# A change to a kernel

A Trainium2 kernel in raw Bass. Each change is traced through the code before it is run; then its result is given, and at the end why.

## The inputs

From the reference program:

~~~python
kernel_name = 'mk_adaln_ffn_d1_seqx_r8_59cd53'
~~~

The reference program's inputs, by name, type and shape:

~~~text
x: float32 [8, 128, 512]
itok_B_0_23: int32 [8]
L0_cond_W: float32 [512, 512]
L0_cond_b: float32 [512]
L0_cond_lora_As: float32 [32, 512, 16]
L0_cond_lora_Bs: float32 [32, 16, 512]
L0_ffn_W_base: float32 [512, 512]
L0_ffn_b_base: float32 [512]
L0_ffn_W_router: float32 [8, 512]
L0_ffn_A: float32 [8, 16, 512]
L0_ffn_B: float32 [8, 512, 16]
~~~

## The kernel

This version passes the check below.

~~~python
from contextlib import ExitStack
import concourse.bass as bass
from concourse import mybir
F32 = mybir.dt.float32
F32R = mybir.dt.float32r
BF16 = mybir.dt.bfloat16
I32 = mybir.dt.int32
U32 = mybir.dt.uint32
ALU = mybir.AluOpType
ACT = mybir.ActivationFunctionType
P = 128
D = 512
KB = D // P
NB = 8
R = 16
NE = 8
SLOTS = 32
IDLE = 28
SCALING = 2.0
WC = D + NE + NE * R
PAIRS = NB // 2
PT = 2 * P
AHEAD = 4
HP = P // 2
CH = D + WC
CB = CH + 4
QP = HP // 2
NC = (P - 6 * R) // 2
NT = NE + NE * R
QB = 280
QA = D - QB
WA = NT + QA
COLS = [slice(0, QB), slice(QB, WC)]
W0_PIECES = [slice(D // 2, D), slice(0, D // 2), slice(D, D + QB), slice(D + QB, CB)]
HSTEP = P + R
LROW, HROW, CROW = 2 * R, 4 * R, 6 * R
GK = CROW + 2 * NC
AW = R + WA + R
T0 = 512 - P
PARTS = [(b, s) for b in range(NB - 2) for s in range(2)] + [(NB - 2, 1), (NB - 2, 0), (NB - 1, 0), (NB - 1, 1)]
def nth(b, s):
    return PARTS.index((b, s)) + 1
def build(nc, x, xn_in, w, tbl, idx, bbase, bt, out):
    with ExitStack() as ctx:
        def sb(name, shape, dt=F32):
            return ctx.enter_context(nc.sbuf_tensor(name, shape, dt))
        def sem(name):
            return ctx.enter_context(nc.semaphore(name))
        wt = sb("wt", [P, KB, CB])
        xt = sb("xt", [P, PAIRS, KB, PT])
        xn = sb("xn", [P, NB, D])
        ab = sb("ab", [P, NB, 2, KB, R])
        btt = sb("btt", [P, D])
        idx_sb = sb("idx_sb", [1, NB], I32)
        wt_hi = sb("wt_hi", [P, KB, CH], F32R)
        wt_lo = sb("wt_lo", [P, KB, CH], F32R)
        x_hi = sb("x_hi", [P, PAIRS, KB, PT], F32R)
        x_lo = sb("x_lo", [P, PAIRS, KB, PT], F32R)
        as_hl = sb("as_hl", [P, NB, KB, 2, R], F32R)
        bs_hi = sb("bs_hi", [P, KB, NB, R], F32R)
        bs_lo = sb("bs_lo", [P, KB, NB, R], F32R)
        bt_hi = sb("bt_hi", [P, D], F32R)
        bt_lo = sb("bt_lo", [P, D], F32R)
        am = sb("am", [P, KB, 2, AW], F32R)
        bm = sb("bm", [P, KB, 2, QB], F32R)
        g_hl = sb("g_hl", [P, 2, WC], F32R)
        g_st = sb("g_st", [P, PAIRS, WC], F32R)
        bsum = sb("bsum", [P, WC])
        bb = sb("bb", [HP, WC])
        c_hl = sb("c_hl", [NC, 2, WC], F32R)
        h_stack = sb("h_stack", [P, PAIRS, 2 * HSTEP])
        h_t = sb("h_t", [P, PAIRS, 2, P], F32R)
        top = sb("top", [P, PAIRS, 2, 8])
        top_at = sb("top_at", [P, PAIRS, 2, 8], U32)
        onehot = sb("onehot", [P, PAIRS, 2, 2, NE])
        diff = sb("diff", [P, PAIRS, 2, 2])
        wk = sb("wk", [P, PAIRS, 2, 2])
        whot = sb("whot", [P, PAIRS, 2, 2, NE])
        we = sb("we", [P, PAIRS, 2, NE])
        hw = sb("hw", [P, PAIRS, 2, P])
        hw_flat = hw[:].rearrange("p a t c -> p (a t c)")
        upper, moved = hw_flat[0:HP, 0:WC], hw_flat[0:NC, 0:WC]
        hw_hi = sb("hw_hi", [P, NB, P], F32R)
        hw_lo = sb("hw_lo", [P, NB, P], F32R)
        ident = sb("ident", [P, P])
        iota = sb("iota", [P, NE])
        ps = ctx.enter_context(nc.psum_tensor("ps", [P, 8, 512], F32))
        G_BANK = 0
        def first_a(p):
            return 0 if p % 2 else 2
        def first_b(p):
            return 6 if p % 2 else 4
        def a_bank(b):
            return ps[:, first_a(b // 2) + b % 2, :]
        def b_bank(b):
            return ps[:, first_b(b // 2) + b % 2, :]
        def x_rounded(p, n):
            return 2 * p + n + 1
        def rt_at(b):
            return 0 if b % 2 else R
        def a_scratch(p):
            n = first_a(p)
            return ps[:, n:n + 2, T0:]
        def b_scratch(p):
            n = first_b(p)
            return ps[:, n:n + 2, T0:]
        def across(p, even, odd, width):
            at = first_a(p) * 512 + even
            step = 512 + odd - even
            flat = ps[:].rearrange("p b c -> p (b c)")
            return flat[:, at:at + 2 * step].rearrange("p (t c) -> p t c", t=2)[:, :, 0:width]
        w0_in = [sem(f"w0_in{n}") for n in range(len(W0_PIECES))]
        w_in = [sem(f"w_in{k}") for k in range(KB)]
        w1_rest_in = sem("w1_rest_in")
        idx_in = sem("idx_in")
        ab_in = sem("ab_in")
        x_in = [sem(f"x_in{p}") for p in range(PAIRS)]
        xn_in_done = [sem(f"xn_in{p}") for p in range(PAIRS)]
        bt_in = sem("bt_in")
        bbase_in = sem("bbase_in")
        const = sem("const")
        id_zero = sem("id_zero")
        w0_hi_done = sem("w0_hi_done")
        w0_first_done = sem("w0_first_done")
        b0_hi_done = sem("b0_hi_done")
        w1_hi_done = sem("w1_hi_done")
        w_hi_done = sem("w_hi_done")
        wc_hi_done = sem("wc_hi_done")
        w_lo_done = sem("w_lo_done")
        wc_lo_done = sem("wc_lo_done")
        ab_hi_done = sem("ab_hi_done")
        bs_lo_done = sem("bs_lo_done")
        as_lo_done = sem("as_lo_done")
        bt_hi_done = sem("bt_hi_done")
        bt_lo_done = sem("bt_lo_done")
        x_hi_done = sem("x_hi_done")
        x_lo_done = sem("x_lo_done")
        m_done = sem("m_done")
        m_hi_done = sem("m_hi_done")
        m_lo_done = sem("m_lo_done")
        bsum_first = sem("bsum_first")
        bsum_done = sem("bsum_done")
        upper_done = sem("upper_done")
        halves_done = sem("halves_done")
        quarter_done = sem("quarter_done")
        moved_in = sem("moved_in")
        folded = sem("folded")
        g_done = sem("g_done")
        g_hi_done = sem("g_hi_done")
        g_lo_done = sem("g_lo_done")
        c_hi_done = sem("c_hi_done")
        c_lo_done = sem("c_lo_done")
        gst_in = [sem(f"gst_in{p}") for p in range(PAIRS)]
        cst_in = sem("cst_in")
        as_put = sem("as_put")
        a_done = sem("a_done")
        stack_done = sem("stack_done")
        ht_ps = sem("ht_ps")
        ht_done = sem("ht_done")
        ht_lo_done = sem("ht_lo_done")
        slot_done = sem("slot_done")
        diff_done = sem("diff_done")
        share_done = sem("share_done")
        hw_done = sem("hw_done")
        hwt_ps = sem("hwt_ps")
        hw_hi_done = sem("hw_hi_done")
        hw_lo_done = sem("hw_lo_done")
        dve_step = sem("dve_step")
        f_done = sem("f_done")
        out_ready = sem("out_ready")
        out_written = sem("out_written")
        block = ctx.enter_context(nc.Block())
        @block.sync
        def _(sp):
            for n in (0, 1):
                sp.dma_start(wt[:, 0, W0_PIECES[n]], w[:, 0, W0_PIECES[n]]).then_inc(w0_in[n], 16)
            sp.dma_start(wt[:, 1, D:CB], w[:, 1, D:CB]).then_inc(w_in[1], 16)
            sp.dma_start(wt[:, 1, 0:D], w[:, 1, 0:D]).then_inc(w1_rest_in, 16)
            for k in range(2, KB):
                sp.dma_start(wt[:, k, :], w[:, k, :]).then_inc(w_in[k], 16)
            sp.dma_start(xt[:, 0], x[:, 0]).then_inc(x_in[0], 16)
            sp.wait_ge(idx_in, 16)
            _, slots = nc.values_load_multi_w_load_instructions(
                idx_sb[0:1, :], engines=[mybir.EngineType.SP], min_val=0, max_val=SLOTS - 1)
            for b, slot in enumerate(slots):
                sp.dma_start(ab[:, b].rearrange("p c k r -> p (c k r)"),
                             tbl[bass.ds(slot, 1)].rearrange("s p n -> (s p) n")).then_inc(ab_in, 16)
            sp.dma_start(bb[QP:HP], bbase).then_inc(bbase_in, 16)
            sp.wait_ge(ab_in, 16 * NB)
            sp.dma_start(xt[:, 1], x[:, 1]).then_inc(x_in[1], 16)
            sp.dma_start(btt[:], bt).then_inc(bt_in, 16)
            for p in range(2, PAIRS):
                sp.dma_start(xt[:, p], x[:, p]).then_inc(x_in[p], 16)
            sp.wait_ge(quarter_done, 2)
            sp.dma_start(moved, bsum[NC:QP]).then_inc(moved_in, 16)
            for p in range(PAIRS):
                rows = slice(2 * R * p, 2 * R * (p + 1))
                if p == 0:
                    sp.wait_ge(g_hi_done, 2)
                sp.dma_start(g_st[0:LROW, p, :].bitcast(F32),
                             g_hl[rows, 0, :].bitcast(F32)).then_inc(gst_in[p], 16)
                sp.dma_start(g_st[HROW:CROW, p, :].bitcast(F32),
                             g_hl[rows, 0, :].bitcast(F32)).then_inc(gst_in[p], 16)
                if p == 0:
                    sp.wait_ge(g_lo_done, 2)
                sp.dma_start(g_st[LROW:HROW, p, :].bitcast(F32),
                             g_hl[rows, 1, :].bitcast(F32)).then_inc(gst_in[p], 16)
                if p == 0:
                    for i, ready in enumerate((c_hi_done, c_lo_done)):
                        sp.wait_ge(ready, 1)
                        sp.dma_start(g_st[CROW + i * NC:CROW + (i + 1) * NC, 0, :].bitcast(F32),
                                     c_hl[:, i, :].bitcast(F32)).then_inc(gst_in[0], 16)
                    for i in range(2):
                        sp.dma_start(g_st[CROW + i * NC:CROW + (i + 1) * NC, 1:PAIRS, :].bitcast(F32),
                                     c_hl[:, i:i + 1, :].bitcast(F32).to_broadcast([NC, PAIRS - 1, WC])
                                     ).then_inc(cst_in, 16)
            for p in range(PAIRS):
                sp.dma_start(xn[:, 2 * p:2 * p + 2, :],
                             xn_in[2 * p:2 * p + 2].rearrange("b p c -> p b c")).then_inc(xn_in_done[p], 16)
            for b in range(NB - 2):
                sp.wait_ge(out_ready, nth(b, 1))
                sp.dma_start(out[b], xn[:, b, :]).then_inc(out_written, 16)
            sp.wait_ge(out_ready, nth(NB - 2, 0))
            sp.dma_start(out[NB - 2], xn[:, NB - 2, :]).then_inc(out_written, 16)
            sp.wait_ge(out_ready, nth(NB - 1, 0))
            sp.dma_start(out[NB - 1, :, 0:QB], xn[:, NB - 1, 0:QB]).then_inc(out_written, 16)
            sp.wait_ge(out_ready, nth(NB - 1, 1))
            sp.dma_start(out[NB - 1, :, QB:D], xn[:, NB - 1, QB:D]).then_inc(out_written, 16)
            sp.wait_ge(out_written, 16 * (NB + 1))
        @block.gpsimd
        def _(pool):
            nc.gpsimd.memset(ident[:], 0.0).then_inc(id_zero, 1)
            nc.gpsimd.memset(h_stack[:], 0.0).then_inc(id_zero, 1)
            pool.wait_ge(id_zero, 2)
            nc.gpsimd.affine_select(out=ident[:], in_=ident[:], compare_op=ALU.not_equal, fill=1.0, base=0,
                                    pattern=[[-1, P]], channel_multiplier=1).then_inc(const, 1)
            for t in range(2):
                nc.gpsimd.memset(h_stack[:, :, t * P + CROW:t * P + GK], 1.0 / SCALING).then_inc(const, 1)
            nc.gpsimd.iota(iota[:], pattern=[[1, NE]], base=0, channel_multiplier=0,
                           allow_small_or_imprecise_dtypes=True).then_inc(const, 1)
            def x_split(p, n):
                pool.wait_ge(x_hi_done, x_rounded(p, n))
                k = slice(2 * n, 2 * n + 2)
                nc.gpsimd.tensor_tensor(x_lo[:, p, k, :], xt[:, p, k, :], x_hi[:, p, k, :].bitcast(F32),
                                        ALU.subtract).then_inc(x_lo_done, 1)
            def put_adapter(b):
                if b >= 2:
                    pool.wait_ge(a_done, b - 1)
                at = AW - R if b % 2 else 0
                nc.gpsimd.tensor_copy(am[:, :, :, at:at + R], as_hl[:, b].bitcast(F32)).then_inc(as_put, 1)
            pool.wait_ge(bs_lo_done, 1)
            pool.wait_ge(ab_hi_done, 2)
            nc.gpsimd.tensor_tensor(as_hl[:, :, :, 1, :], ab[:, :, 0], as_hl[:, :, :, 0, :].bitcast(F32),
                                    ALU.subtract).then_inc(as_lo_done, 1)
            pool.wait_ge(as_lo_done, 1)
            put_adapter(0)
            put_adapter(1)
            for p in range(2):
                for n in range(2):
                    x_split(p, n)
            put_adapter(2)
            x_split(2, 0)
            put_adapter(3)
            x_split(2, 1)
            put_adapter(4)
            x_split(3, 0)
            put_adapter(5)
            x_split(3, 1)
            put_adapter(6)
            put_adapter(7)
        @block.scalar
        def _(act):
            def hi(dst, src):
                return nc.scalar.activation(dst, src, ACT.Copy)
            for n in (2, 3):
                act.dma_start(wt[:, 0, W0_PIECES[n]], w[:, 0, W0_PIECES[n]]).then_inc(w0_in[n], 16)
            act.dma_start(idx_sb[:], idx).then_inc(idx_in, 16)
            act.wait_ge(w0_in[0], 16)
            for i in (2, 3):
                c = slice(i * P, (i + 1) * P)
                hi(wt_hi[:, 0, c], wt[:, 0, c]).then_inc(w0_hi_done, 1)
            act.wait_ge(w0_in[3], 16)
            hi(wt_hi[:, 0, D + QB:CH], wt[:, 0, D + QB:CH]).then_inc(wc_hi_done, 1)
            act.wait_ge(w0_in[2], 16)
            nc.scalar.activation(bsum[:], wt[:, 0, D:CH], ACT.Copy,
                                 scale=wt[:, 0, CH:CH + 1]).then_inc(bsum_first, 1)
            def w_high(k):
                act.wait_ge(w_in[k], 16)
                hi(wt_hi[:, k, D:CH], wt[:, k, D:CH]).then_inc(wc_hi_done, 1)
                if k > 1:
                    hi(wt_hi[:, k, 0:D], wt[:, k, 0:D]).then_inc(w_hi_done, 1)
            def x_high(p):
                act.wait_ge(x_in[p], 16)
                for k in range(0, KB, 2):
                    hi(x_hi[:, p, k:k + 2, :], xt[:, p, k:k + 2, :]).then_inc(x_hi_done, 1)
            w_high(1)
            w_high(2)
            w_high(3)
            x_high(0)
            act.wait_ge(ab_in, 16 * NB)
            hi(bs_hi[:].rearrange("p k b r -> p b k r"), ab[:, :, 1]).then_inc(ab_hi_done, 1)
            hi(as_hl[:, :, :, 0, :], ab[:, :, 0]).then_inc(ab_hi_done, 1)
            for i in range(KB):
                act.wait_ge(m_done, i + 1)
                hi(bm[:, i, 0, :], ps[:, 2 * i, 0:QB]).then_inc(m_hi_done, 1)
                hi(am[:, i, 0, R:R + WA], ps[:, 2 * i + 1, 0:WA]).then_inc(m_hi_done, 1)
            x_high(1)
            act.wait_ge(bt_in, 16)
            nc.scalar.activation(bt_hi[:], btt[:], ACT.Copy, scale=SCALING).then_inc(bt_hi_done, 1)
            act.wait_ge(g_done, 1)
            for s, c in enumerate(COLS):
                hi(g_hl[:, 0, c], ps[:, G_BANK + s, 0:c.stop - c.start]).then_inc(g_hi_done, 1)
            act.wait_ge(folded, 1)
            hi(c_hl[:, 0], bsum[0:NC]).then_inc(c_hi_done, 1)
            x_high(2)
            x_high(3)
            def stack_t(p):
                act.wait_ge(ht_ps, p + 1)
                nc.scalar.activation(h_t[0:GK, p], b_scratch(p)[0:GK], ACT.Copy,
                                     scale=SCALING).then_inc(ht_done, 1)
            def shares(p):
                act.wait_ge(diff_done, p + 1)
                nc.scalar.activation(wk[:, p], diff[:, p], ACT.Sigmoid).then_inc(share_done, 1)
            def weighted_hi(p):
                act.wait_ge(hwt_ps, p + 1)
                hi(hw_hi[:, 2 * p:2 * p + 2, :], a_scratch(p)).then_inc(hw_hi_done, 1)
            stack_t(0)
            shares(0)
            stack_t(1)
            weighted_hi(0)
            shares(1)
            weighted_hi(1)
            for p in range(2, PAIRS):
                stack_t(p)
                shares(p)
                weighted_hi(p)
        @block.vector
        def _(dve):
            steps = [0]
            def link(ins):
                steps[0] += 1
                ins.then_inc(dve_step, 1)
                dve.wait_ge(dve_step, steps[0])
            def lo(dst, src, high):
                return nc.vector.tensor_tensor(dst, src, high.bitcast(F32), ALU.subtract)
            def bias_sum(k):
                if k == 1:
                    dve.wait_ge(bsum_first, 1)
                else:
                    dve.wait_ge(bsum_done, k - 1)
                nc.vector.scalar_tensor_tensor(out=bsum[:], in0=wt[:, k, D:CH], scalar=wt[:, k, CH:CH + 1],
                                               in1=bsum[:], op0=ALU.mult, op1=ALU.add).then_inc(bsum_done, 1)
            b0 = slice(D, D + QB)
            dve.wait_ge(w0_in[2], 16)
            nc.vector.tensor_copy(wt_hi[:, 0, b0], wt[:, 0, b0]).then_inc(b0_hi_done, 1)
            dve.wait_ge(b0_hi_done, 1)
            lo(wt_lo[:, 0, b0], wt[:, 0, b0], wt_hi[:, 0, b0]).then_inc(wc_lo_done, 1)
            dve.wait_ge(w0_in[1], 16)
            nc.vector.tensor_copy(wt_hi[:, 0, 0:D // 2], wt[:, 0, 0:D // 2]).then_inc(w0_first_done, 1)
            dve.wait_ge(wc_hi_done, 1)
            lo(wt_lo[:, 0, D + QB:CH], wt[:, 0, D + QB:CH], wt_hi[:, 0, D + QB:CH]).then_inc(wc_lo_done, 1)
            dve.wait_ge(w0_first_done, 1)
            dve.wait_ge(w0_hi_done, 2)
            lo(wt_lo[:, 0, 0:D], wt[:, 0, 0:D], wt_hi[:, 0, 0:D]).then_inc(w_lo_done, 1)
            for k in range(1, KB):
                if k == 1:
                    dve.wait_ge(w1_rest_in, 16)
                    nc.vector.tensor_copy(wt_hi[:, 1, 0:D], wt[:, 1, 0:D]).then_inc(w1_hi_done, 1)
                dve.wait_ge(wc_hi_done, k + 1)
                lo(wt_lo[:, k, D:CH], wt[:, k, D:CH], wt_hi[:, k, D:CH]).then_inc(wc_lo_done, 1)
                if k == 1:
                    dve.wait_ge(w1_hi_done, 1)
                else:
                    dve.wait_ge(w_hi_done, k - 1)
                lo(wt_lo[:, k, 0:D], wt[:, k, 0:D], wt_hi[:, k, 0:D]).then_inc(w_lo_done, 1)
                if k > 1:
                    bias_sum(k - 1)
            bias_sum(KB - 1)
            dve.wait_ge(bsum_done, KB - 1)
            nc.vector.tensor_copy(upper, bsum[HP:P]).then_inc(upper_done, 1)
            dve.wait_ge(upper_done, 1)
            nc.vector.tensor_tensor(bsum[0:HP], bsum[0:HP], upper, ALU.add).then_inc(halves_done, 1)
            dve.wait_ge(ab_hi_done, 1)
            lo(bs_lo[:].rearrange("p k b r -> p b k r"), ab[:, :, 1],
               bs_hi[:].rearrange("p k b r -> p b k r")).then_inc(bs_lo_done, 1)
            for i in range(KB):
                if i == 2:
                    dve.wait_ge(bbase_in, 16)
                    dve.wait_ge(halves_done, 1)
                    nc.vector.tensor_tensor(upper[0:QP], bsum[QP:HP], bb[QP:HP], ALU.add).then_inc(quarter_done, 1)
                    dve.wait_ge(quarter_done, 1)
                    nc.vector.tensor_tensor(bsum[0:QP], bsum[0:QP], upper[0:QP], ALU.add).then_inc(quarter_done, 1)
                dve.wait_ge(m_hi_done, 2 * i + 1)
                lo(bm[:, i, 1, :], ps[:, 2 * i, 0:QB], bm[:, i, 0, :]).then_inc(m_lo_done, 1)
                dve.wait_ge(m_hi_done, 2 * i + 2)
                lo(am[:, i, 1, R:R + WA], ps[:, 2 * i + 1, 0:WA], am[:, i, 0, R:R + WA]).then_inc(m_lo_done, 1)
            dve.wait_ge(moved_in, 16)
            nc.vector.tensor_tensor(bsum[0:NC], bsum[0:NC], moved, ALU.add).then_inc(folded, 1)
            for s, c in enumerate(COLS):
                dve.wait_ge(g_hi_done, s + 1)
                lo(g_hl[:, 1, c], ps[:, G_BANK + s, 0:c.stop - c.start], g_hl[:, 0, c]).then_inc(g_lo_done, 1)
            dve.wait_ge(c_hi_done, 1)
            lo(c_hl[:, 1], bsum[0:NC], c_hl[:, 0]).then_inc(c_lo_done, 1)
            dve.wait_ge(bt_hi_done, 1)
            nc.vector.scalar_tensor_tensor(out=bt_lo[:], in0=btt[:], scalar=SCALING, in1=bt_hi[:].bitcast(F32),
                                           op0=ALU.mult, op1=ALU.subtract).then_inc(bt_lo_done, 1)
            def stack(p):
                copies = h_stack[:, p].rearrange("p (t c) -> p t c", t=2)[:, :, 0:CROW]
                dve.wait_ge(a_done, 2 * p + 2)
                if p == 0:
                    dve.wait_ge(const, 4)
                nc.vector.tensor_copy(
                    copies.rearrange("p t (l c) -> p t l c", l=3)[:, :, :, 0:R],
                    across(p, 0, WA, R)[:, :, None, :].to_broadcast([P, 2, 3, R])).then_inc(stack_done, 1)
            def split(p):
                rows = slice(HROW, CROW)
                dve.wait_ge(ht_done, p + 1)
                nc.vector.scalar_tensor_tensor(
                    out=h_t[rows, p], in0=b_scratch(p)[rows], scalar=SCALING,
                    in1=h_t[rows, p].bitcast(F32), op0=ALU.mult, op1=ALU.subtract).then_inc(ht_lo_done, 1)
            def choose(p):
                logits = [a_bank(2 * p + t)[:, rt_at(t):rt_at(t) + NE] for t in range(2)]
                dve.wait_ge(slot_done, p + 1)
                for t in range(2):
                    link(nc.vector.max(top[:, p, t, :], logits[t]))
                nc.vector.tensor_tensor(diff[:, p], top[:, p, :, 0:2], top[:, p, :, 1::-1],
                                        ALU.subtract).then_inc(diff_done, 1)
                for t in range(2):
                    link(nc.vector.max_index(top_at[:, p, t, :], top[:, p, t, :], logits[t]))
                link(nc.vector.tensor_tensor(
                    onehot[:, p], iota[:, None, None, :].to_broadcast([P, 2, 2, NE]),
                    top_at[:, p, :, 0:2, None].to_broadcast([P, 2, 2, NE]), ALU.is_equal))
            def weigh(p):
                dve.wait_ge(share_done, p + 1)
                link(nc.vector.tensor_tensor(whot[:, p], onehot[:, p],
                                             wk[:, p, :, :, None].to_broadcast([P, 2, 2, NE]), ALU.mult))
                link(nc.vector.tensor_tensor(we[:, p], whot[:, p, :, 0, :], whot[:, p, :, 1, :], ALU.add))
                nc.vector.tensor_tensor(
                    hw[:, p].rearrange("p t (e r) -> p t e r", e=NE),
                    across(p, R + NE, NE, P).rearrange("p t (e r) -> p t e r", e=NE),
                    we[:, p, :, :, None].to_broadcast([P, 2, NE, R]), ALU.mult).then_inc(hw_done, 1)
            def weighted_lo(p):
                dve.wait_ge(hw_hi_done, p + 1)
                lo(hw_lo[:, 2 * p:2 * p + 2, :], a_scratch(p), hw_hi[:, 2 * p:2 * p + 2, :]).then_inc(hw_lo_done, 1)
            def finish(b, s):
                if nth(b, s) % 4 == 1:
                    dve.wait_ge(xn_in_done[b // 2], 16)
                at = rt_at(b) + NT
                c, src = ((slice(0, QB), b_bank(b)[:, 0:QB]), (slice(QB, D), a_bank(b)[:, at:at + QA]))[s]
                dve.wait_ge(f_done, nth(b, s))
                nc.vector.tensor_tensor(xn[:, b, c], src, xn[:, b, c], ALU.add).then_inc(out_ready, 1)
            def finish_block(b):
                finish(b, 0)
                finish(b, 1)
            stack(0)
            split(0)
            stack(1)
            choose(0)
            weigh(0)
            split(1)
            weighted_lo(0)
            choose(1)
            finish_block(0)
            weigh(1)
            finish_block(1)
            weighted_lo(1)
            stack(2)
            finish_block(2)
            split(2)
            finish_block(3)
            choose(2)
            weigh(2)
            stack(3)
            weighted_lo(2)
            split(3)
            choose(3)
            weigh(3)
            finish_block(4)
            weighted_lo(3)
            finish_block(5)
            finish(6, 1)
            finish(6, 0)
            finish(7, 0)
            finish(7, 1)
        @block.tensor
        def _(pe):
            mm = nc.tensor.matmul
            one = nc.const_aps.tensor(1.0, [P, P], BF16)
            for _ in range(IDLE):
                mm(ps[:, 7, 0:P], one, one, start=True, stop=True)
            def m_part(k, i, s, a, c, first=False, last=False):
                cols = COLS[s]
                return mm(ps[:, 2 * i + s, 0:cols.stop - cols.start], a[:, k, i * P:(i + 1) * P],
                          c[:, k, D + cols.start:D + cols.stop], start=first, stop=last)
            pe.wait_ge(b0_hi_done, 1)
            for pair in ((2, 3), (0, 1)):
                if pair[0] == 0:
                    pe.wait_ge(w0_first_done, 1)
                for i in pair:
                    if i >= 2:
                        pe.wait_ge(w0_hi_done, i - 1)
                    m_part(0, i, 0, wt_hi, wt_hi, first=True)
                pe.wait_ge(wc_lo_done, 1)
                for i in pair:
                    m_part(0, i, 0, wt_hi, wt_lo)
            pe.wait_ge(wc_hi_done, 1)
            for i in range(KB):
                m_part(0, i, 1, wt_hi, wt_hi, first=True)
            pe.wait_ge(wc_lo_done, 2)
            for i in range(KB):
                m_part(0, i, 1, wt_hi, wt_lo)
            pe.wait_ge(w_lo_done, 1)
            for s in range(2):
                for i in range(KB):
                    m_part(0, i, s, wt_lo, wt_hi)
            for k in range(1, KB - 1):
                if k == 1:
                    pe.wait_ge(w1_hi_done, 1)
                else:
                    pe.wait_ge(w_hi_done, k - 1)
                pe.wait_ge(wc_hi_done, k + 1)
                for s in range(2):
                    for i in range(KB):
                        m_part(k, i, s, wt_hi, wt_hi)
                pe.wait_ge(wc_lo_done, k + 2)
                for s in range(2):
                    for i in range(KB):
                        m_part(k, i, s, wt_hi, wt_lo)
                pe.wait_ge(w_lo_done, k + 1)
                for s in range(2):
                    for i in range(KB):
                        m_part(k, i, s, wt_lo, wt_hi)
            k = KB - 1
            pe.wait_ge(w_hi_done, KB - 2)
            pe.wait_ge(wc_hi_done, KB)
            pe.wait_ge(wc_lo_done, KB + 1)
            pe.wait_ge(w_lo_done, KB)
            for i in range(KB):
                for s in range(2):
                    m_part(k, i, s, wt_hi, wt_hi)
                    m_part(k, i, s, wt_hi, wt_lo)
                    last = m_part(k, i, s, wt_lo, wt_hi, last=True)
                last.then_inc(m_done, 1)
            pe.wait_ge(ab_hi_done, 1)
            pe.wait_ge(bs_lo_done, 1)
            pe.wait_ge(m_lo_done, 2)
            for s, c in enumerate(COLS):
                for k in range(KB):
                    for n, (a, v) in enumerate(((bs_hi, wt_hi), (bs_hi, wt_lo), (bs_lo, wt_hi))):
                        last = mm(ps[:, G_BANK + s, 0:c.stop - c.start], a[:, k].rearrange("p b r -> p (b r)"),
                                  v[:, k, D + c.start:D + c.stop],
                                  start=(k == 0 and n == 0), stop=(k == KB - 1 and n == 2))
            last.then_inc(g_done, 1)
            def routed(b, rows=range(KB)):
                if b == 2:
                    pe.wait_ge(g_lo_done, 2)
                if rows[0] == 0:
                    if b % 2 == 0:
                        pe.wait_ge(x_hi_done, x_rounded(b // 2, 1))
                        pe.wait_ge(x_lo_done, b + 2)
                    if b >= AHEAD:
                        pe.wait_ge(out_ready, nth(b - AHEAD, 1))
                    pe.wait_ge(as_put, b + 1)
                at = R if b % 2 else 0
                p, tok = b // 2, slice((b % 2) * P, (b % 2 + 1) * P)
                for i in rows:
                    if b == 0 and i != 1:
                        pe.wait_ge(m_lo_done, 2 * max(i + 1, 2))
                    for n, (v, level) in enumerate(((x_hi, 0), (x_hi, 1), (x_lo, 0))):
                        last = mm(a_bank(b)[:, 0:R + WA], v[:, p, i, tok], am[:, i, level, at:at + R + WA],
                                  start=(i == 0 and n == 0), stop=False, skip_group_check=True)
                if rows[-1] == KB - 1:
                    last.then_inc(a_done, 1)
            def plain(b, rows=range(KB)):
                pe.wait_ge(ht_lo_done, b // 2 + 1)
                p, tok = b // 2, slice((b % 2) * P, (b % 2 + 1) * P)
                for i in rows:
                    for n, (v, level) in enumerate(((x_hi, 0), (x_hi, 1), (x_lo, 0))):
                        mm(b_bank(b)[:, 0:QB], v[:, p, i, tok], bm[:, i, level, :],
                           start=(i == 0 and n == 0), stop=False, skip_group_check=True)
            def stack_transpose(p):
                if p == 0:
                    pe.wait_ge(const, 1)
                pe.wait_ge(stack_done, p + 1)
                for t in range(2):
                    last = mm(b_bank(2 * p + t)[0:GK, T0:], h_stack[:, p, t * P:t * P + GK], ident[:],
                              is_transpose=True, start=True, stop=True, skip_group_check=True)
                last.then_inc(ht_ps, 1)
            def slots_routed(p):
                if p == 1:
                    pe.wait_ge(cst_in, 32)
                pe.wait_ge(ht_lo_done, p + 1)
                pe.wait_ge(gst_in[p], 48 if p else 80)
                for t in range(2):
                    at = rt_at(t)
                    last = mm(a_bank(2 * p + t)[:, at:at + WA], h_t[0:GK, p, t, :], g_st[0:GK, p, QB:WC],
                              start=False, stop=False, skip_group_check=True)
                last.then_inc(slot_done, 1)
            def slots_plain(b):
                mm(b_bank(b)[:, 0:QB], h_t[0:GK, b // 2, b % 2, :], g_st[0:GK, b // 2, 0:QB],
                   start=False, stop=False, skip_group_check=True)
            def weighted_transpose(p):
                pe.wait_ge(hw_done, p + 1)
                for t in range(2):
                    last = mm(a_bank(2 * p + t)[:, T0:], hw[:, p, t, :], ident[:],
                              is_transpose=True, start=False, stop=False, skip_group_check=True)
                last.then_inc(hwt_ps, 1)
            def experts(b, s):
                if b == 0 and s == 0:
                    pe.wait_ge(bt_hi_done, 1)
                    pe.wait_ge(bt_lo_done, 1)
                pe.wait_ge(hw_lo_done, b // 2 + 1)
                at = rt_at(b) + NT
                dst, c = ((b_bank(b)[:, 0:QB], slice(0, QB)), (a_bank(b)[:, at:at + QA], slice(QB, D)))[s]
                for n, (v, m) in enumerate(((hw_hi, bt_hi), (hw_hi, bt_lo), (hw_lo, bt_hi))):
                    last = mm(dst, v[:, b, :], m[:, c], start=False, stop=(n == 2), skip_group_check=True)
                last.then_inc(f_done, 1)
            def experts_block(b):
                experts(b, 0)
                experts(b, 1)
            routed(0)
            routed(1)
            routed(2, range(0, 2))
            stack_transpose(0)
            routed(2, range(2, KB))
            routed(3)
            slots_routed(0)
            plain(0)
            stack_transpose(1)
            plain(1)
            weighted_transpose(0)
            slots_plain(0)
            slots_plain(1)
            slots_routed(1)
            plain(2)
            experts_block(0)
            experts_block(1)
            plain(3)
            slots_plain(2)
            slots_plain(3)
            routed(4)
            weighted_transpose(1)
            routed(5)
            experts_block(2)
            stack_transpose(2)
            experts_block(3)
            routed(6, range(0, 2))
            slots_routed(2)
            routed(6, range(2, KB))
            routed(7)
            weighted_transpose(2)
            plain(4, range(0, 1))
            stack_transpose(3)
            plain(4, range(1, KB))
            plain(5, range(0, 1))
            slots_routed(3)
            plain(5, range(1, KB))
            slots_plain(4)
            slots_plain(5)
            experts_block(4)
            experts_block(5)
            weighted_transpose(3)
            plain(6)
            experts(6, 1)
            slots_plain(6)
            experts(6, 0)
            plain(7)
            slots_plain(7)
            experts(7, 0)
            experts(7, 1)
def kernel(**inputs):
    import numpy as np
    import concourse.bacc as bacc
    from concourse.bass_utils import run_bass_kernel_spmd
    def a(name):
        return np.asarray(inputs[name])
    def blocks(m):
        return m.reshape(m.shape[0] // P, P, m.shape[1]).transpose(1, 0, 2)
    x = a("x").reshape(PAIRS, PT, KB, P).transpose(3, 0, 2, 1)
    wb, b_base = a("L0_ffn_W_base"), a("L0_ffn_b_base")
    wc = np.concatenate([wb[:QB], a("L0_ffn_W_router"), a("L0_ffn_A").reshape(NE * R, D), wb[QB:]])
    bias = np.repeat(a("L0_cond_b").reshape(KB, P).T[:, :, None], CB - CH, axis=2)
    w = np.concatenate([blocks(a("L0_cond_W")), blocks(wc.T), bias], axis=2)
    by_slot = [m.reshape(SLOTS, KB, P, R).transpose(0, 2, 1, 3).reshape(SLOTS, P, KB * R)
               for m in (a("L0_cond_lora_As"), a("L0_cond_lora_Bs").transpose(0, 2, 1))]
    arrays = {
        "x_t": x,
        "x_n": a("x"),
        "w_chunks": w,
        "adapters": np.concatenate(by_slot, axis=2),
        "slots": a("itok_B_0_23").reshape(1, NB),
        "b_base": np.concatenate([np.concatenate([b_base[:QB], np.zeros(NT, b_base.dtype), b_base[QB:]])[None],
                                  np.zeros((QP - 1, WC), b_base.dtype)]),
        "b_t": a("L0_ffn_B").transpose(0, 2, 1).reshape(NE * R, D),
    }
    arrays = {k: np.ascontiguousarray(v) for k, v in arrays.items()}
    nc = bacc.Bacc("TRN2", target_bir_lowering=False, num_devices=1)
    args = [nc.dram_tensor(k, v.shape, mybir.dt.from_np(v.dtype), kind="ExternalInput").ap()
            for k, v in arrays.items()]
    args.append(nc.dram_tensor("out_n", (NB, P, D), F32, kind="ExternalOutput").ap())
    build(nc, *args)
    got = run_bass_kernel_spmd(nc, [arrays], core_ids=[0]).results[0]["out_n"]
    return np.asarray(got)
~~~

## The check

Each version is built for the chip and then run in the instruction-level simulator with its race detector on. The run must end, and the outputs must be finite and agree with the reference within bounds. A version can fail by a data race, a semaphore race, a deadlock, NaN or inf, wrong values, a read of memory that it has not written, or a refusal by the build. The simulator fills memory that was never written with NaN and refuses most reads of bytes that still belong to an earlier tile.

## Change 1, to the kernel above

~~~diff
--- before.py
+++ after.py
@@ -66,7 +66,7 @@
         g_hl = sb("g_hl", [P, 2, WC], F32R)
         g_st = sb("g_st", [P, PAIRS, WC], F32R)
         bsum = sb("bsum", [P, WC])
-        bb = sb("bb", [HP, WC])
+        bb = sb("bb", [P, WC])
         c_hl = sb("c_hl", [NC, 2, WC], F32R)
         h_stack = sb("h_stack", [P, PAIRS, 2 * HSTEP])
         h_t = sb("h_t", [P, PAIRS, 2, P], F32R)
@@ -142,6 +142,8 @@
         bsum_done = sem("bsum_done")
         upper_done = sem("upper_done")
         halves_done = sem("halves_done")
+        bb_zero = sem("bb_zero")
+        quarter_put = sem("quarter_put")
         quarter_done = sem("quarter_done")
         moved_in = sem("moved_in")
         folded = sem("folded")
@@ -179,19 +181,20 @@
             for k in range(2, KB):
                 sp.dma_start(wt[:, k, :], w[:, k, :]).then_inc(w_in[k], 16)
             sp.dma_start(xt[:, 0], x[:, 0]).then_inc(x_in[0], 16)
+            sp.wait_ge(bb_zero, 1)
+            sp.dma_start(bb[HP:HP + 1], bbase).then_inc(bbase_in, 16)
             sp.wait_ge(idx_in, 16)
             _, slots = nc.values_load_multi_w_load_instructions(
                 idx_sb[0:1, :], engines=[mybir.EngineType.SP], min_val=0, max_val=SLOTS - 1)
             for b, slot in enumerate(slots):
                 sp.dma_start(ab[:, b].rearrange("p c k r -> p (c k r)"),
                              tbl[bass.ds(slot, 1)].rearrange("s p n -> (s p) n")).then_inc(ab_in, 16)
-            sp.dma_start(bb[QP:HP], bbase).then_inc(bbase_in, 16)
             sp.wait_ge(ab_in, 16 * NB)
             sp.dma_start(xt[:, 1], x[:, 1]).then_inc(x_in[1], 16)
             sp.dma_start(btt[:], bt).then_inc(bt_in, 16)
             for p in range(2, PAIRS):
                 sp.dma_start(xt[:, p], x[:, p]).then_inc(x_in[p], 16)
-            sp.wait_ge(quarter_done, 2)
+            sp.wait_ge(quarter_done, 1)
             sp.dma_start(moved, bsum[NC:QP]).then_inc(moved_in, 16)
             for p in range(PAIRS):
                 rows = slice(2 * R * p, 2 * R * (p + 1))
@@ -238,6 +241,8 @@
                 nc.gpsimd.memset(h_stack[:, :, t * P + CROW:t * P + GK], 1.0 / SCALING).then_inc(const, 1)
             nc.gpsimd.iota(iota[:], pattern=[[1, NE]], base=0, channel_multiplier=0,
                            allow_small_or_imprecise_dtypes=True).then_inc(const, 1)
+            pool.wait_ge(const, 4)
+            nc.gpsimd.memset(bb[HP:P], 0.0).then_inc(bb_zero, 1)
             def x_split(p, n):
                 pool.wait_ge(x_hi_done, x_rounded(p, n))
                 k = slice(2 * n, 2 * n + 2)
@@ -301,6 +306,9 @@
             hi(bs_hi[:].rearrange("p k b r -> p b k r"), ab[:, :, 1]).then_inc(ab_hi_done, 1)
             hi(as_hl[:, :, :, 0, :], ab[:, :, 0]).then_inc(ab_hi_done, 1)
             for i in range(KB):
+                if i == 2:
+                    act.wait_ge(halves_done, 1)
+                    nc.scalar.activation(upper[0:QP], bsum[QP:HP], ACT.Copy).then_inc(quarter_put, 1)
                 act.wait_ge(m_done, i + 1)
                 hi(bm[:, i, 0, :], ps[:, 2 * i, 0:QB]).then_inc(m_hi_done, 1)
                 hi(am[:, i, 0, R:R + WA], ps[:, 2 * i + 1, 0:WA]).then_inc(m_hi_done, 1)
@@ -377,7 +385,8 @@
                     bias_sum(k - 1)
             bias_sum(KB - 1)
             dve.wait_ge(bsum_done, KB - 1)
-            nc.vector.tensor_copy(upper, bsum[HP:P]).then_inc(upper_done, 1)
+            dve.wait_ge(bbase_in, 16)
+            nc.vector.tensor_tensor(upper, bsum[HP:P], bb[HP:P], ALU.add).then_inc(upper_done, 1)
             dve.wait_ge(upper_done, 1)
             nc.vector.tensor_tensor(bsum[0:HP], bsum[0:HP], upper, ALU.add).then_inc(halves_done, 1)
             dve.wait_ge(ab_hi_done, 1)
@@ -385,10 +394,7 @@
                bs_hi[:].rearrange("p k b r -> p b k r")).then_inc(bs_lo_done, 1)
             for i in range(KB):
                 if i == 2:
-                    dve.wait_ge(bbase_in, 16)
-                    dve.wait_ge(halves_done, 1)
-                    nc.vector.tensor_tensor(upper[0:QP], bsum[QP:HP], bb[QP:HP], ALU.add).then_inc(quarter_done, 1)
-                    dve.wait_ge(quarter_done, 1)
+                    dve.wait_ge(quarter_put, 1)
                     nc.vector.tensor_tensor(bsum[0:QP], bsum[0:QP], upper[0:QP], ALU.add).then_inc(quarter_done, 1)
                 dve.wait_ge(m_hi_done, 2 * i + 1)
                 lo(bm[:, i, 1, :], ps[:, 2 * i, 0:QB], bm[:, i, 0, :]).then_inc(m_lo_done, 1)
@@ -689,8 +695,7 @@
         "w_chunks": w,
         "adapters": np.concatenate(by_slot, axis=2),
         "slots": a("itok_B_0_23").reshape(1, NB),
-        "b_base": np.concatenate([np.concatenate([b_base[:QB], np.zeros(NT, b_base.dtype), b_base[QB:]])[None],
-                                  np.zeros((QP - 1, WC), b_base.dtype)]),
+        "b_base": np.concatenate([b_base[:QB], np.zeros(NT, b_base.dtype), b_base[QB:]]).reshape(1, WC),
         "b_t": a("L0_ffn_B").transpose(0, 2, 1).reshape(NE * R, D),
     }
     arrays = {k: np.ascontiguousarray(v) for k, v in arrays.items()}
~~~

### Trace

1. The hunks in order.
 - `bb` goes from `[HP, WC]` to `[P, WC]`.
 - New semaphores `bb_zero` and `quarter_put`.
 - SP: `bbase` now lands in `bb[HP:HP + 1]`, issued after `bb_zero` and before the slot loads; the old load into `bb[QP:HP]` goes. The wait before the `moved` DMA falls from `quarter_done` 2 to 1.
 - Pool: a wait on `const` 4, then a memset of `bb[HP:P]`.
 - ACT: at `i == 2`, a wait on `halves_done` and a copy of `bsum[QP:HP]` into `upper[0:QP]`.
 - DVE: `upper` becomes a sum of `bsum[HP:P]` and `bb[HP:P]` after `bbase_in`. At `i == 2` three waits and one add go, and `quarter_put` is waited on.
 - Host: `b_base` becomes one row `(1, WC)`.

2. Constants. P=128, HP=64, QP=32, R=16, NC=(128-96)/2=16. NT=8+128=136, QB=280, QA=232, WC=512+136=648. The host row has 280+136+232=648 entries, so `.reshape(1, WC)` holds. The DMA destination `bb[64:65]` is [1, 648] and the source is [1, 648], so the shapes agree.

3. Does the larger `bb` cost space? A partition's share is 648*4=2592 bytes before and after; only the partition count grows from 64 to 128. An SBUF tensor's bytes lie at one offset over the partitions, and no other buffer changes its row size. If the allocator reserves the range on all partitions, growth is zero; at the most it is 2592 bytes on the upper half. Small growth; two more semaphores on a list of well under a hundred stay below the 256 on the core, of which some are reserved.

4. Are all bytes of `bb[64:128]` written before DVE reads them? The writers are `nc.gpsimd.memset(bb[HP:P], 0.0).then_inc(bb_zero, 1)` for rows 64 to 127, and the DMA for row 64. SP has `sp.wait_ge(bb_zero, 1)` before that DMA, so the two writes to row 64 are ordered memset first. DVE has `dve.wait_ge(bbase_in, 16)`, the full count of the only DMA on that semaphore. The Trainium skill's DMA page says the full 16 means all data landed. Reaching it implies that `bb_zero` was met, so rows 65 to 127 are zero too. No NaN enters here.

5. The Pool wait. `const` receives 1 from `affine_select`, 2 from the two `h_stack` memsets and 1 from `iota`: 4 in all. `pool.wait_ge(const, 4)` is therefore reachable and needs every increment. Those instructions wait only on `id_zero` 2, raised by two Pool memsets. The new memset touches only `bb`, and its Pool neighbours (`iota`, then the as_hl subtraction) touch other buffers. Other readers of `const`, PE at 1 and DVE at 4, see the same increments as before.

6. Can the earlier SP wait close a cycle? SP stops at `bb_zero` before `idx_in` and the slot loads. Pool reaches its memset without anything from SP. All `wt` loads and `xt[:, 0]` are already issued. SP then proceeds to `bbase`, index and adapters. No cycle at this point.

7. DVE order now: bias_sum(1..3), wait `bsum_done` 3, wait `bbase_in` 16, upper add, wait `upper_done`, halves add, then wait `ab_hi_done` 1. `bbase_in` depends only on SP and Pool, as in step 6. ACT's `ab_hi_done` comes after `x_high(0)` and `ab_in`, neither needing DVE. Both resolve.

8. ACT loop by hand. At i=0 it waits on `m_done` 1 and makes `m_hi_done` 2. At i=1 it waits on `m_done` 2 and makes `m_hi_done` 4. At i=2 it waits on `halves_done` 1, makes the copy, raises `quarter_put` 1, then waits on `m_done` 3. The halves add lies on DVE before the `bs_lo` work and before every `m_lo`, so it needs nothing from this ACT loop. `m_done` needs only the weight splits, all earlier on DVE than the bias fold's waits. At i=3 it is unchanged.

9. DVE loop by hand. i=0 needs `m_hi_done` 1 and 2, i=1 needs 3 and 4. At i=2 it waits on `quarter_put` 1, which ACT raises after its i=1 work without waiting on any `m_lo_done`. Then `m_hi_done` 5 follows from ACT's next instructions. PE's G group needs `bs_lo_done` and `m_lo_done` 2, both earlier. No cycle is seen.

10. The removed `dve.wait_ge(halves_done, 1)`: the surviving add reads and writes `bsum[0:QP]`, last written by the DVE halves add. The Trainium skill's VectorE page warns that DVE queue order does not make such a read safe. What orders it now is a chain: halves add completes, `halves_done`, ACT's wait, ACT's copy completes, `quarter_put`, DVE's wait. The chain covers the full `bsum[0:32]`, as `halves_done` comes from the instruction that wrote it.

11. The `upper[0:QP]` bytes. Earlier accesses are DVE's write of `upper` (before `upper_done`) and the halves add's read, both finished when ACT passes `halves_done`. ACT then overwrites rows 0 to 31, and DVE reads them after `quarter_put`. ACT reads `bsum[32:64]`, written by the halves add, also behind `halves_done`. Later `bsum` writes hit rows 0 to 31 only, so no overlap.

12. Is `quarter_done` 1 enough for SP? Only one incrementing instruction remains: the add into `bsum[0:QP]`. SP's DMA reads `bsum[16:32]`, written by it, and writes `moved`, hw rows 0 to 15, read by it through `upper[0:QP]`. Its completion covers both. A remaining wait for 2 would have hung, but line `sp.wait_ge(quarter_done, 1)` is the only reader left. Then `moved_in` 16 orders the fold, and `weigh(0)` writes `hw` later on DVE, after `quarter_put`, `moved_in` and, for the fold's own read of `moved`, `c_hi_done` (raised by ACT behind `folded`) were waited on.

13. Operand rules. Upper add: both SBUF inputs start at partition 64, same quadrant, output at 0, 64 partitions; this avoids the two-quadrant pattern. Surviving add: both inputs start at 0. The ACT copy goes from start 32 to start 0 over 32 partitions in SBUF, dtype fp32, which ScalarE may read and write. The GpSimd memset from 64 over 64 partitions is in SBUF, not PSUM.

14. Values. bias sits in row 64, is carried to row 0 of `upper`, and the halves add puts it in `bsum[0]`. Before, it sat at row 32 and came into row 0 by the quarter add. Is it counted once? `upper[0:32]` is replaced by ACT with `bsum[32:64]`, which carry no bias (their `bb` rows 96 to 127 are zero), and the quarter add then leaves row 0 with one bias. The fold of rows 16 to 31 into 0 to 15 is the same. Only fp32 rounding order differs.

15. Weighing. No wait lacks its increment, each removed wait is replaced by a chain, and no buffer is read before it is written. The riskiest new access is DVE's read-modify-write of `bsum[0:QP]` without its own halves wait; `dve.wait_ge(quarter_put, 1)` closes it through ACT's `halves_done` wait. The expectation is a pass, with leftover risk in how strictly the checker carries order through a third engine.

Verdict before the run: it passes the check (chance of passing: 94 in 100).

### Result

The version passed the check. It also gave the right result on a Trainium2 chip.

## Why change 1 passed

A near version failed with a data race:

~~~text
RaceCondition: Serialization hazard (Pool instruction with Q7 core 4 writing SBUF partitions 64-79 then Pool instruction with Q7 core 0 writing SBUF partitions 64-79): the earlier instruction is Pool instruction #11 and engine Pool is only synchronized with Pool instructions through #6 when the current instruction issues; two Q7 cores both reading, or both writing, the same 16 SBUF partitions at the same time can corrupt data and hang the Pool engine (seen on trn2 hardware). Make the Pool engine wait for the earlier instruction's completion before it issues the current one.
Earlier instruction:
[cut]
~~~

From that version to this one:

~~~diff
--- before.py
+++ after.py
@@ -242,4 +242,5 @@
             nc.gpsimd.iota(iota[:], pattern=[[1, NE]], base=0, channel_multiplier=0,
                            allow_small_or_imprecise_dtypes=True).then_inc(const, 1)
+            pool.wait_ge(const, 4)
             nc.gpsimd.memset(bb[HP:P], 0.0).then_inc(bb_zero, 1)
             def x_split(p, n):
~~~

The edit could most easily have broken at the new Pool write `nc.gpsimd.memset(bb[HP:P], 0.0)`. Its operand starts at partition 64, and the Q7 cores are counted from that start, so core 0 writes partitions 64-79. The earlier Pool instructions on `ident`, `h_stack` and `iota` start at 0, so in them core 4 writes 64-79. Different buffers do not help: the message's rule is that two cores must not write the same 16 partitions at once.

`pool.wait_ge(const, 4)` makes Pool wait for all of `affine_select`, both `h_stack` memsets and `iota`, because together they give exactly 4. The near version differs only by lacking that line. Its message says that the earlier instruction is #11 and that Pool is synchronized only through #6 when the current one issues. Instruction #11 is likely `iota` or one of its neighbours; the message as printed does not name it.

The other side is ordered too. The next Pool work, on `as_hl`, starts at 0 again, and sits behind `pool.wait_ge(bs_lo_done, 1)`. DVE raises that after `dve.wait_ge(bbase_in, 16)`, whose DMA follows `sp.wait_ge(bb_zero, 1)`.

The trace in hindsight. The pass rests on steps 4 to 12, whose chains hold when recounted: `const` reaches 1 + 2 + 1 = 4, and `quarter_done` has one increment left.

Step 5 is incomplete. It showed that the `const` wait can be met and that the neighbours "touch other buffers", but never asked which Q7 cores write partitions 64-79, a hazard this wait guards against. Step 15 therefore ranked the DVE add on `bsum[0:QP]` as riskiest, while the near run points to the Pool memset.

The result settles step 15's doubt about order carried through a third engine for the checker; the chip run gave right values. Whether the near version harms a chip run is not run here. No step rested on left-out lines.

To carry over. When a Pool instruction is added whose operand starts at another partition than its Pool neighbours' operands, map the Q7 cores from each start and find the completion wait on both sides, even if the buffers differ.
